# A change to a kernel

A Trainium2 kernel in Tile for eight cores. Each change is traced through the code before it is run; then its result is given, and at the end why.

## The inputs

From the reference program:

~~~python
kernel_name = 'mk_xattn_ffn_d1_seqx_r4_75c39f'
~~~

The reference program's inputs, by name, type and shape, before any split over the cores:

~~~text
x: bfloat16 [8, 256, 512]
ctx_2048: bfloat16 [8, 256, 512]
L0_xattn_theta_w: bfloat16 [128, 256]
L0_xattn_theta_b: bfloat16 [128]
L0_xattn_phi_w: bfloat16 [128, 256]
L0_xattn_phi_b: bfloat16 [128]
L0_xattn_g_w: bfloat16 [128, 256]
L0_xattn_g_b: bfloat16 [128]
L0_xattn_ln_gamma: bfloat16 [128, 512]
L0_xattn_ln_beta: bfloat16 [128, 512]
L0_xattn_out_w: bfloat16 [256, 128]
L0_xattn_out_b: bfloat16 [256]
L0_ffn_gate_w: bfloat16 [32, 512]
L0_ffn_w_gate: bfloat16 [32, 512, 192]
L0_ffn_w_up: bfloat16 [32, 512, 192]
L0_ffn_w_down: bfloat16 [32, 192, 512]
~~~

## The kernel

This version passes the check below. Lines that stand in the diff are not repeated here, as marked.

~~~python
import numpy as np
import concourse.bass as bass
import concourse.tile as tile
from concourse import mybir
from concourse.dve_ops import TENSOR_SCALAR_MUL_SAT, TENSOR_TENSOR_REDUCE
BF = mybir.dt.bfloat16
F16 = mybir.dt.float16
F32 = mybir.dt.float32
I32 = mybir.dt.int32
ACT = mybir.ActivationFunctionType
ALU = mybir.AluOpType
AX = mybir.AxisListType
PE = mybir.EngineType.PE
ACTE = mybir.EngineType.Activation
DVE = mybir.EngineType.DVE
BFMAX = 3.3895313892515355e38
CORES = ("core_a", "core_b", "hbm")
NE = 32
NS = 2048
WIN = 256
EPS = 1e-5
def input_shard_spec():
    return {"x": (CORES, None, None), "ctx_2048": (CORES, None, None)}
def _load(nc, ap, engine, lo, hi):
    return nc.values_load(
        ap, engines=[engine], min_val=lo, max_val=hi,
        skip_runtime_bounds_check_because="counts of a one-hot mask over 256 tokens, 8 per token",
    )
def kernel(tc, ins, outs):
    nc = tc.nc
    out = outs[0]
    x_d, c_d = ins["x"], ins["ctx_2048"]
    wg_d, wu_d, wd_d = ins["L0_ffn_w_gate"], ins["L0_ffn_w_up"], ins["L0_ffn_w_down"]
    p = np.arange(128)
    ident_np = np.eye(128, dtype=np.float16)
    tri = np.zeros((128, 2, 256), np.float16)
    idn2 = np.zeros((128, 2, 256), np.float16)
    for t in range(2):
        tri[:, t, :] = (t * 128 + p)[:, None] < np.arange(256)[None, :]
        idn2[:, t, :] = (t * 128 + p)[:, None] == np.arange(256)[None, :]
    tri32 = (np.arange(32)[:, None] < np.arange(32)[None, :]).astype(np.float16)
    negs = -np.arange(NS, dtype=np.float16)[None, :]
    iota = np.broadcast_to(np.arange(NS, dtype=np.float16), (32, NS)).copy()
    c_tri = nc.inline_tensor(np.concatenate([tri.reshape(128, 512), idn2.reshape(128, 512)], 1), name="c_tri")
    c_tri32 = nc.inline_tensor(tri32, name="c_tri32")
    c_negs = nc.inline_tensor(negs, name="c_negs")
    c_io256 = nc.inline_tensor(np.broadcast_to(np.arange(WIN, dtype=np.float16), (128, WIN)).copy(), name="c_io256")
    c_iota = nc.inline_tensor(iota, name="c_iota")
    c_id = nc.inline_tensor(ident_np, name="c_id")
# ... lines 50 to 56 stand in the diff
        c_sb = ct([128, 2, 512], BF, "c_sb")
        nc.sync.dma_start(out=x_sb[:], in_=x_d[0].rearrange("(t p) f -> p t f", p=128))
        nc.scalar.dma_start(out=c_sb[:], in_=c_d[0].rearrange("(t p) f -> p t f", p=128))
        id16 = ct([128, 128], F16, "id16")
        nc.sync.dma_start(out=id16[:], in_=c_id[:, :])
        wraw = ct([128, 3, 256], BF, "wraw")
        for i, nm in enumerate(("phi", "theta", "g")):
            nc.scalar.dma_start(out=wraw[:, i, :], in_=ins[f"L0_xattn_{nm}_w"][:, :])
        owraw = ct([128, 2, 128], BF, "owraw")
        nc.scalar.dma_start(out=owraw[:], in_=ins["L0_xattn_out_w"].rearrange("(t p) l -> p t l", p=128))
        gwraw = ct([32, 512], BF, "gwraw")
        nc.scalar.dma_start(out=gwraw[:], in_=ins["L0_ffn_gate_w"][:, :])
        bias_bf = ct([128, 5], BF, "bias_bf")
        for i, nm in enumerate(("theta_b", "phi_b", "g_b")):
            nc.gpsimd.dma_start(out=bias_bf[:, i:i + 1], in_=ins[f"L0_xattn_{nm}"].rearrange("(p o) -> p o", o=1))
        for t in range(2):
            nc.gpsimd.dma_start(out=bias_bf[:, 3 + t:4 + t],
                                in_=ins["L0_xattn_out_b"][t * 128:(t + 1) * 128].rearrange("(p o) -> p o", o=1))
        gam = ct([128, 512], BF, "gam")
        bet = ct([128, 512], BF, "bet")
        nc.scalar.dma_start(out=gam[:], in_=ins["L0_xattn_ln_gamma"][:, :])
        nc.scalar.dma_start(out=bet[:], in_=ins["L0_xattn_ln_beta"][:, :])
        tri_sb = ct([128, 2, 2, 256], F16, "tri_sb")
        nc.gpsimd.dma_start(out=tri_sb[:].rearrange("p a t f -> p (a t f)"), in_=c_tri[:, :])
        tri32_sb = ct([32, 32], F16, "tri32_sb")
        nc.gpsimd.dma_start(out=tri32_sb[:], in_=c_tri32[:, :])
        E_sb = ct([33, NS], F16, "E_sb")
        iota_sb = ct([32, NS], F16, "iota_sb")
        nc.gpsimd.dma_start(out=E_sb[32:33, :], in_=c_negs[:, :])
        nc.gpsimd.dma_start(out=iota_sb[:], in_=c_iota[:, :])
        io256 = ct([128, WIN], F16, "io256")
        nc.gpsimd.dma_start(out=io256[:], in_=c_io256[:, :])
        ones16 = ct([128, 1], F16, "ones16")
        nc.vector.memset(ones16[:], 1.0)
        onesf = ct([128, 128], F32, "onesf")
# ... lines 92 to 97 stand in the diff
        nc.vector.tensor_copy(out=bias[:], in_=bias_bf[:])
        idb = ct([128, 128], BF, "idb")
        nc.vector.tensor_copy(out=idb[:], in_=id16[:])
# ... lines 101 to 118 stand in the diff
        WT = ct([32, 256], F16, "WT")
        noff = ct([32, 4], F32, "noff")
        n16 = ct([32, 1], F16, "n16")
        tbl = ct([1, 64], I32, "tbl")
        with tc.sbuf_pool(name="att", bufs=1) as att, tc.psum_pool(name="aps", bufs=4) as aps, \
                tc.psum_pool(name="apt", bufs=2) as apt, tc.sbuf_pool(name="awk", bufs=2) as awk:
            wT = att.tile([128, 3, 2, 128], BF, name="wT")
            pt = apt.tile([128, 1024], BF, name="ptr", tag="ptr")
            for i in range(3):
                for k in range(2):
                    j = 2 * i + k
                    nc.tensor.transpose(pt[:, j * 128:(j + 1) * 128], wraw[:, i, k * 128:(k + 1) * 128], idb[:])
            nc.vector.tensor_copy(out=wT[:].rearrange("p a b c -> p (a b c)"), in_=pt[:, 0:768])
            owT = att.tile([128, 256], BF, name="owT")
            gwT = att.tile([128, 4, 32], BF, name="gwT")
            pt = apt.tile([128, 1024], BF, name="ptr2", tag="ptr")
            for t in range(2):
                nc.tensor.transpose(pt[:, t * 128:(t + 1) * 128], owraw[:, t, :], idb[:])
            for k in range(4):
                nc.tensor.transpose(pt[:, 256 + k * 32:288 + k * 32], gwraw[:, k::4], idb[0:32, 0:32])
# ... lines 139 to 148 stand in the diff
                st = awk.tile([128, 6], F32, name="st")
                mv = awk.tile([128, 2], F32, name="mv")
                nc.vector.bn_stats(out=st[:], in_=x_sb[:, t, :])
                nc.vector.bn_aggr(out=mv[:], in_=st[:])
                rs = rstd_of(mv[:, 1:2], "rs1")
                nc.vector.tensor_scalar(out=xn[:, t, :], in0=x_sb[:, t, :], scalar1=mv[:, 0:1], scalar2=rs[:],
                                        op0=ALU.subtract, op1=ALU.mult)
            th = att.tile([128, 512], F16, name="th")
            ph = att.tile([128, 512], F16, name="ph")
            ps = aps.tile([128, 512], F32, name="ps", tag="ps")
            for k in range(2):
                nc.tensor.matmul(ps[:], lhsT=wT[:, 1, k, :], rhs=c_sb[:, k, :], start=(k == 0), stop=(k == 1))
            nc.scalar.activation(out=th[:], in_=ps[:], func=ACT.Identity, bias=bias[:, 0:1])
            ps = aps.tile([128, 512], F32, name="ps", tag="ps")
            for k in range(2):
                nc.tensor.matmul(ps[:], lhsT=wT[:, 0, k, :], rhs=xn[:, k, :], start=(k == 0), stop=(k == 1))
            nc.vector.tensor_scalar(out=ph[:], in0=ps[:], scalar1=bias[:, 1:2], scalar2=None, op0=ALU.add)
            g_sb = att.tile([128, 4, 128], F16, name="g_sb")
            ps = aps.tile([128, 512], F32, name="ps", tag="ps")
            for s in range(4):
                for k in range(2):
                    nc.tensor.matmul(ps[:, s * 128:(s + 1) * 128], lhsT=xn[:, k, s * 128:(s + 1) * 128],
                                     rhs=wT[:, 2, k, :], start=(k == 0), stop=(k == 1))
            nc.scalar.activation(out=g_sb[:].rearrange("p a b -> p (a b)"), in_=ps[:], func=ACT.Copy)
            xc = att.tile([128, 2, 512], F32, name="xc")
            for t in range(2):
                nc.vector.scalar_tensor_tensor(out=xc[:, t, :], in0=x_sb[:, t, :], scalar=bias[:, 3 + t:4 + t],
                                               in1=c_sb[:, t, :], op0=ALU.add, op1=ALU.add)
            tx = att.tile([128, 512], F32, name="tx")
            PT = att.tile([128, 4, 512], F16, name="PT")
            stx = att.tile([128, 4, 6], F32, name="stx")
            pstx = aps.tile([128, 512], F32, name="pstx", tag="pstx", bufs=1)
            for t in range(4):
                sl = slice(t * 128, (t + 1) * 128)
                ps = aps.tile([128, 512], F32, name="ps", tag="ps")
                nc.tensor.matmul(ps[:], lhsT=th[:, sl], rhs=ph[:], start=True, stop=True)
                nm = awk.tile([128, 1], F32, name="nm")
                sm = awk.tile([128, 1], F32, name="sm")
                nc.vector.tensor_reduce(out=nm[:], in_=ps[:], axis=AX.X, op=ALU.max, negate=True)
                P = awk.tile([128, 512], F16, name="P")
                nc.scalar.activation(out=P[:], in_=ps[:], func=ACT.Exp, bias=nm[:], accum_out=sm[:])
                nc.vector.reciprocal(out=sm[:], in_=sm[:])
                nc.vector.tensor_scalar(out=P[:], in0=P[:], scalar1=sm[:], scalar2=None, op0=ALU.mult)
                pt = apt.tile([128, 4, 128], F16, name="ptp", tag="ptr")
                for s in range(4):
                    nc.tensor.transpose(pt[:, s, :], P[:, s * 128:(s + 1) * 128], id16[:])
                nc.vector.tensor_copy(out=PT[:, :, sl], in_=pt[:])
                for s in range(4):
                    nc.tensor.matmul(pstx[:, sl], lhsT=g_sb[:, s, :], rhs=PT[:, s, sl], start=(s == 0), stop=(s == 3))
                nc.scalar.activation(out=tx[:, sl], in_=pstx[:, sl], func=ACT.Identity, bias=bias[:, 2:3])
                nc.vector.bn_stats(out=stx[:, t, :], in_=tx[:, sl])
            mv = awk.tile([128, 2], F32, name="mvx")
            nc.vector.bn_aggr(out=mv[:], in_=stx[:].rearrange("p a b -> p (a b)"))
            nc.vector.scalar_tensor_tensor(out=mv[:, 1:2], in0=mv[:, 0:1], scalar=mv[:, 0:1], in1=mv[:, 1:2],
                                           op0=ALU.mult, op1=ALU.add)
            psm = apt.tile([128, 2], F32, name="psm", tag="ptr")
            nc.tensor.matmul(psm[:], lhsT=onesf[:], rhs=mv[:], start=True, stop=True)
            mq = awk.tile([128, 2], F32, name="mq")
            nc.vector.tensor_copy(out=mq[:], in_=psm[:])
            nv = awk.tile([128, 1], F32, name="nv")
            nc.vector.scalar_tensor_tensor(out=nv[:], in0=mq[:, 0:1], scalar=mq[:, 0:1], in1=mq[:, 1:2],
                                           op0=ALU.mult, op1=ALU.subtract)
            nc.vector.tensor_scalar(out=nv[:], in0=nv[:], scalar1=-1.0, scalar2=None, op0=ALU.mult)
            rs = rstd_of(nv[:], "rsx")
            h = att.tile([128, 512], F16, name="h")
            nc.vector.scalar_tensor_tensor(out=tx[:], in0=tx[:], scalar=mq[:, 0:1], in1=gam[:],
                                           op0=ALU.subtract, op1=ALU.mult)
            nc.vector.scalar_tensor_tensor(out=tx[:], in0=tx[:], scalar=rs[:], in1=bet[:],
                                           op0=ALU.mult, op1=ALU.add)
            nc.vector.tensor_scalar(out=h[:], in0=tx[:], scalar1=0.0, scalar2=None, op0=ALU.max)
            xnT = att.tile([128, 4, 256], F16, name="xnT")
            for t in range(2):
                ps = aps.tile([128, 512], F32, name="ps", tag="ps")
                nc.tensor.matmul(ps[:], lhsT=owT[:, t * 128:(t + 1) * 128], rhs=h[:], start=True, stop=True)
                nc.vector.tensor_tensor(out=x2[:, t, :], in0=ps[:], in1=xc[:, t, :], op=ALU.add)
                st = awk.tile([128, 6], F32, name="st")
                mv2 = awk.tile([128, 2], F32, name="mv")
# ... lines 226 to 236 stand in the diff
                    nc.tensor.matmul(pl[:], lhsT=xnT[:, k, t * 128:(t + 1) * 128], rhs=gwT[:, k, :],
                                     start=(k == 0), stop=(k == 3))
                lg = awk.tile([128, 32], F32, name="lg")
                nc.vector.tensor_copy(out=lg[:], in_=pl[:])
                m8 = awk.tile([128, 8], F32, name="m8")
                nc.vector.max(out=m8[:], in_=lg[:])
                rep = awk.tile([128, 32], F32, name="rep")
                nc.vector.match_replace(out=rep[:], in_to_replace=m8[:], in_values=lg[:], imm_value=-3e38)
                nc.vector.tensor_scalar(out=M16[:, t, :], in0=rep[:], scalar1=-1e38, scalar2=None, op0=ALU.is_lt)
                nmx = awk.tile([128, 1], F32, name="nmx")
                nc.vector.tensor_scalar(out=nmx[:], in0=m8[:, 0:1], scalar1=-1.0, scalar2=None, op0=ALU.mult)
                ex = awk.tile([128, 32], F32, name="ex")
                ssum = awk.tile([128, 2], F32, name="ssum")
                nc.scalar.activation(out=ex[:], in_=lg[:], func=ACT.Exp, bias=nmx[:], accum_out=ssum[:, 0:1])
                nc.vector.tensor_tensor(out=ex[:], in0=ex[:], in1=M16[:, t, :], op=ALU.mult)
                nc.vector.tensor_reduce(out=ssum[:, 1:2], in_=ex[:], axis=AX.X, op=ALU.add)
                nc.vector.scalar_tensor_tensor(out=ssum[:, 0:1], in0=ssum[:, 0:1], scalar=1e-9, in1=ssum[:, 1:2],
                                               op0=ALU.mult, op1=ALU.max)
                nc.vector.reciprocal(out=ssum[:, 1:2], in_=ssum[:, 0:1])
                nc.vector.tensor_scalar(out=W16[:, t, :], in0=ex[:], scalar1=ssum[:, 1:2], scalar2=None, op0=ALU.mult)
        with tc.sbuf_pool(name="moe", bufs=1) as moe, tc.sbuf_pool(name="mwk", bufs=2) as mwk:
            yT = moe.tile([128, 4, NS + WIN], BF, name="yT")
            PTw = moe.tile([128, 16, 256], F16, name="PTw")
            pos = moe.tile([128, 2, NE], F32, name="pos")
            with tc.psum_pool(name="tps", bufs=2) as tps:
                pa = tps.tile([32, 256], F32, name="pa", tag="a")
                pb = tps.tile([32, 256], F32, name="pb", tag="a")
                pc = tps.tile([32, 256], F32, name="pc", tag="a")
                pn = tps.tile([32, 1], F32, name="pn", tag="b")
                po = tps.tile([32, 1], F32, name="po", tag="b")
                pr = tps.tile([1, 64], F32, name="pr", tag="b")
                pp = tps.tile([128, 2, NE], F32, name="pp", tag="q")
                for t in range(2):
                    for u in range(2):
                        nc.tensor.matmul(pp[:, t, :], lhsT=tri_sb[:, 0, u, t * 128:(t + 1) * 128], rhs=M16[:, u, :],
                                         start=(u == 0), stop=(u == 1))
                nc.vector.scalar_tensor_tensor(out=pos[:], in0=pp[:], scalar=1.0, in1=M16[:],
                                               op0=ALU.add, op1=ALU.mult)
                nc.vector.tensor_scalar(out=pos[:], in0=pos[:], scalar1=-1.0, scalar2=None, op0=ALU.add)
                for t in range(2):
                    nc.tensor.matmul(pn[:], lhsT=M16[:, t, :], rhs=ones16[:], start=(t == 0), stop=(t == 1))
                for t in range(2):
                    nc.tensor.matmul(pa[:], lhsT=M16[:, t, :], rhs=tri_sb[:, 0, t, :], start=(t == 0), stop=(t == 1))
                for t in range(2):
                    nc.tensor.matmul(pb[:], lhsT=M16[:, t, :], rhs=tri_sb[:, 1, t, :], start=(t == 0), stop=(t == 1))
                nc.vector.tensor_copy(out=n16[:], in_=pn[:])
                nc.vector.tensor_copy(out=noff[:, 0:1], in_=pn[:])
                nc.scalar.activation(out=MT[:], in_=pb[:], func=ACT.Copy)
                nc.tensor.matmul(po[:], lhsT=tri32_sb[:], rhs=n16[:], start=True, stop=True)
                nc.vector.tensor_copy(out=noff[:, 1:2], in_=po[:])
                nc.vector.tensor_scalar(out=noff[:, 2:3], in0=po[:], scalar1=1.0, scalar2=None, op0=ALU.add)
                nc.vector.tensor_tensor(out=noff[:, 3:4], in0=noff[:, 0:1], in1=noff[:, 1:2], op=ALU.add)
                gt = mwk.tile([32, 256], F32, name="gt")
                nc.vector.scalar_tensor_tensor(out=gt[:], in0=pa[:], scalar=noff[:, 2:3], in1=MT[:],
                                               op0=ALU.add, op1=ALU.mult)
                nc.vector.tensor_scalar(out=G_sb[0:32, :], in0=gt[:], scalar1=-1.0, scalar2=None, op0=ALU.add)
                for t in range(2):
                    nc.tensor.matmul(pr[:, 0:32], lhsT=ones16[:], rhs=M16[:, t, :], start=(t == 0), stop=(t == 1))
                nc.vector.tensor_scalar(out=tbl[:, 0:32], in0=pr[:, 0:32], scalar1=1.0, scalar2=None, op0=ALU.max)
                nc.tensor.matmul(pr[:, 32:64], lhsT=n16[:], rhs=tri32_sb[:], start=True, stop=True)
                nc.vector.tensor_copy(out=tbl[:, 32:64], in_=pr[:, 32:64])
                for t in range(2):
                    nc.tensor.matmul(pc[:], lhsT=W16[:, t, :], rhs=tri_sb[:, 1, t, :], start=(t == 0), stop=(t == 1))
                nc.scalar.activation(out=WT[:], in_=pc[:], func=ACT.Copy)
                for c in range(4):
                    cs = slice(c * 512, (c + 1) * 512)
                    ge = mwk.tile([32, 512], F16, name="ge")
                    nc.vector.tensor_scalar(out=ge[:], in0=iota_sb[:, cs], scalar1=noff[:, 1:2], scalar2=None,
# ... lines 305 to 414 stand in the diff
~~~

## The check

Each version is built for the chip and then run in the instruction-level simulator with its race detector on. The run must end, and the outputs must be finite and agree with the reference within bounds. A version can fail by a data race, a semaphore race, a deadlock, NaN or inf, wrong values, a read of memory that it has not written, or a refusal by the build. The simulator fills memory that was never written with NaN and refuses most reads of bytes that still belong to an earlier tile. Tile gives a tile its slot at its first write; tiles of one tag take their slots in the order in which the code first writes them, while other ready work may be reordered; a deadlock over slots is found when the kernel is built.

## Change 1, to the kernel above

~~~diff
--- before.py
+++ after.py
@@ -50,7 +50,7 @@
     import contextlib
     with contextlib.ExitStack() as es:
         const = es.enter_context(tc.sbuf_pool(name="const", bufs=1))
-        wpool = es.enter_context(tc.sbuf_pool(name="wts", bufs=8))
+        wpool = es.enter_context(tc.sbuf_pool(name="wts", bufs=12))
         def ct(shape, dt, name):
             return const.tile(shape, dt, name=name)
         x_sb = ct([128, 2, 512], BF, "x_sb")
@@ -92,6 +92,8 @@
         nc.vector.memset(onesf[:], 1.0 / 128.0)
         epsb = ct([128, 1], F32, "epsb")
         nc.vector.memset(epsb[:], EPS)
+        mhalf = ct([128, 1], F32, "mhalf")
+        nc.vector.memset(mhalf[:], -0.5)
         G_sb = ct([33, 256], F16, "G_sb")
         nc.vector.memset(G_sb[32:33, :], 1.0)
         bias = ct([128, 5], F32, "bias")
@@ -101,18 +103,18 @@
         wgrp = []
         for g in range(NE // 2):
             e0 = 2 * g
-            wgu = wpool.tile([128, 2, 4, 384], BF, name="wgu")
+            wg = wpool.tile([128, 2, 768], BF, name="wg")
+            wu = wpool.tile([128, 2, 768], BF, name="wu")
             wd1 = wpool.tile([128, 2, 512], BF, name="wd1")
             wd2 = wpool.tile([128, 512], BF, name="wd2")
+            nc.sync.dma_start(out=wg[:], in_=wg_d[e0:e0 + 2].rearrange("e (p k) i -> p e (k i)", k=4))
+            nc.sync.dma_start(out=wu[:], in_=wu_d[e0:e0 + 2].rearrange("e (p k) i -> p e (k i)", k=4))
+            nc.sync.dma_start(out=wd1[:], in_=wd_d[e0:e0 + 2, 0:128, :].rearrange("e i h -> i e h"))
             for j in range(2):
-                nc.sync.dma_start(out=wgu[:, j, :, 0:192], in_=wg_d[e0 + j].rearrange("(p k) i -> p k i", k=4))
-                nc.sync.dma_start(out=wgu[:, j, :, 192:384], in_=wu_d[e0 + j].rearrange("(p k) i -> p k i", k=4))
-            nc.gpsimd.dma_start(out=wd1[:], in_=wd_d[e0:e0 + 2, 64:192, :].rearrange("e i h -> i e h"))
-            for j in range(2):
-                nc.gpsimd.dma_start(out=wd2[64 * j:64 * j + 64, :], in_=wd_d[e0 + j, 0:64, :])
-            wgrp.append((wgu, wd1, wd2))
+                nc.sync.dma_start(out=wd2[64 * j:64 * j + 64, :], in_=wd_d[e0 + j, 128:192, :])
+            wgrp.append((wg, wu, wd1, wd2))
         x2 = ct([128, 2, 512], F32, "x2")
-        xn2 = ct([128, 2, 512], F16, "xn2")
+        xn2 = ct([128, 2, 4, 128], F16, "xn2")
         M16 = ct([128, 2, NE], F16, "M16")
         W16 = ct([128, 2, NE], F16, "W16")
         MT = ct([32, 256], F32, "MT")
@@ -139,10 +141,9 @@
             nc.vector.tensor_copy(out=owT[:], in_=pt[:, 0:256])
             nc.vector.tensor_copy(out=gwT[:].rearrange("p a b -> p (a b)"), in_=pt[:, 256:384])
             def rstd_of(var_ap, name):
-                lv = awk.tile([128, 1], F32, name=name + "l")
                 rs = awk.tile([128, 1], F32, name=name + "r")
-                nc.scalar.activation(out=lv[:], in_=var_ap, func=ACT.Ln, bias=epsb[:])
-                nc.scalar.activation(out=rs[:], in_=lv[:], func=ACT.Exp, scale=-0.5)
+                nc.vector.tensor_scalar(out=rs[:], in0=var_ap, scalar1=EPS, scalar2=None, op0=ALU.add)
+                nc.gpsimd.tensor_tensor(out=rs[:], in0=rs[:], in1=mhalf[:], op=ALU.pow)
                 return rs
             xn = att.tile([128, 2, 512], F16, name="xn")
             for t in range(2):
@@ -226,11 +227,12 @@
                 nc.vector.bn_stats(out=st[:], in_=x2[:, t, :])
                 nc.vector.bn_aggr(out=mv2[:], in_=st[:])
                 rs = rstd_of(mv2[:, 1:2], "rs1")
-                nc.vector.tensor_scalar(out=xn2[:, t, :], in0=x2[:, t, :], scalar1=mv2[:, 0:1], scalar2=rs[:],
-                                        op0=ALU.subtract, op1=ALU.mult)
+                nc.vector.tensor_scalar(out=xn2[:, t].rearrange("q k p -> q p k"),
+                                        in0=x2[:, t, :].rearrange("q (p k) -> q p k", k=4), scalar1=mv2[:, 0:1],
+                                        scalar2=rs[:], op0=ALU.subtract, op1=ALU.mult)
                 pt = apt.tile([128, 4, 128], F16, name="ptp", tag="ptr")
                 for k in range(4):
-                    nc.tensor.transpose(pt[:, k, :], xn2[:, t, k::4], id16[:])
+                    nc.tensor.transpose(pt[:, k, :], xn2[:, t, k, :], id16[:])
                 nc.vector.tensor_copy(out=xnT[:, :, t * 128:(t + 1) * 128], in_=pt[:])
                 pl = aps.tile([128, 32], F32, name="pl", tag="ps")
                 for k in range(4):
@@ -305,110 +307,208 @@
                                             op0=ALU.is_ge)
                     nc.vector.scalar_tensor_tensor(out=E_sb[0:32, cs], in0=iota_sb[:, cs], scalar=noff[:, 3:4],
                                                    in1=ge[:], op0=ALU.is_lt, op1=ALU.mult)
-                for j in range(16):
+            fin = moe.tile([128, 2, 512], BF, name="fin")
+            with tc.psum_pool(name="eps", bufs=1) as eps, tc.sbuf_pool(name="hwk", bufs=2) as hwk:
+                xg = eps.tile([128, 4, WIN], F32, name="xg")
+                ABp = [eps.tile([128, 2, WIN], F32, name=f"AB{i}") for i in range(2)]
+                Cp = [eps.tile([128, 2, WIN], F32, name=f"C{i}") for i in range(2)]
+                py = eps.tile([128, 4, WIN], F32, name="py")
+                h2buf = [[moe.tile([128, WIN], BF, name=f"h2_{j}_{b}") for b in range(2)] for j in range(2)]
+                for j in range(2):
+                    for b in range(2):
+                        nc.gpsimd.memset(h2buf[j][b][:], 0.0)
+                sem_y = [tc.alloc_semaphore(f"sem_y{i}") for i in range(2)]
+                wcs = {}
+                def third(g):
+                    wg, wu, _, _ = wgrp[g]
+                    wc = hwk.tile([128, 8, 128], BF, name="wc", bufs=3)
+                    nc.gpsimd.tensor_copy(out=wc[:, :, 0:64],
+                                          in_=wg[:].rearrange("p e (k i) -> p (e k) i", k=4)[:, :, 128:192])
+                    nc.gpsimd.tensor_copy(out=wc[:, :, 64:128],
+                                          in_=wu[:].rearrange("p e (k i) -> p (e k) i", k=4)[:, :, 128:192])
+                    wcs[g] = wc
+                def consts(eng, vals):
+                    rs = {}
+                    for v in vals:
+                        r = eng.alloc_register(f"c{v}_{eng.engine}".replace(".", "_"))
+                        eng.reg_mov(r, v)
+                        rs[v] = r
+                    return rs
+                c_pe = consts(nc.tensor, (1,))
+                c_ac = consts(nc.scalar, (1, 4, WIN))
+                c_dv = consts(nc.vector, (1, 4, WIN, NS + WIN))
+                offs = {}
+                sh = {}
+                def loadm(base, q, engine, lo, hi):
+                    _, vals = nc.values_load_multi_w_load_instructions(
+                        tbl[0:1, base + 4 * q:base + 4 * q + 4], engines=[engine], min_val=lo, max_val=hi,
+                        skip_runtime_bounds_check_because="counts of a one-hot mask over 256 tokens, 8 per token")
+                    return vals
+                def shapes(q):
+                    one = (c_pe[1], c_pe[1])
+                    n = loadm(0, q, PE, 1, WIN)
+                    rg = [nc.tensor.shape_register(4 * (q % 8) + i) for i in range(4)]
+                    nc.tensor.move_shape(rg, [[(c_pe[1], v), one, one, one] for v in n])
+                    n = loadm(0, q, ACTE, 1, WIN)
+                    one = (c_ac[1], c_ac[1])
+                    ra = [nc.scalar.shape_register(8 * (q % 4) + i) for i in range(8)]
+                    for i in range(0, 4, 2):
+                        sp = []
+                        for v in n[i:i + 2]:
+                            sp += [[(c_ac[1], v), one, one, one], [(c_ac[1], v), (c_ac[WIN], c_ac[4]), one, one]]
+                        nc.scalar.move_shape(ra[2 * i:2 * i + 4], sp)
+                    n = loadm(0, q, DVE, 1, WIN)
+                    o = loadm(32, q, DVE, 0, NS)
+                    one = (c_dv[1], c_dv[1])
+                    va = [nc.vector.shape_register(16 * (q % 2) + i) for i in range(12)]
+                    for i in range(4):
+                        nc.vector.move_shape(va[3 * i:3 * i + 3],
+                                             [[(c_dv[1], n[i]), one, one, one],
+                                              [(c_dv[1], n[i]), (c_dv[WIN], c_dv[4]), one, one],
+                                              [(c_dv[1], n[i]), (c_dv[NS + WIN], c_dv[4]), one, one]])
+                        sh[4 * q + i] = (rg[i], ra[2 * i], ra[2 * i + 1], va[3 * i], va[3 * i + 1], va[3 * i + 2])
+                        offs[4 * q + i] = o[i]
+                Pes, xTs, hs = {}, {}, {}
+                def onehot(e):
+                    Pe = hwk.tile([128, 2, WIN], BF, name="Pe", bufs=3)
+                    va = sh[e][3]
+                    for t in range(2):
+                        nc.vector.tensor_scalar(out=Pe[:, t, :].shape_from_register(va),
+                                                in0=io256[:].shape_from_register(va),
+                                                scalar1=pos[:, t, e:e + 1], scalar2=None, op0=ALU.is_equal)
+                    Pes[e] = Pe
+                def gather(e):
+                    rp, ra, rb = sh[e][0:3]
+                    for k in range(4):
+                        for t in range(2):
+                            nc.tensor.matmul(xg[:, k, :].shape_from_register(rp), lhsT=xn2[:, t, k, :],
+                                             rhs=Pes[e][:, t, :].shape_from_register(rp),
+                                             start=(t == 0), stop=(t == 1))
+                    xT = hwk.tile([128, 4, WIN], BF, name="xT", bufs=3)
+                    nc.scalar.activation(out=xT[:].shape_from_register(rb), in_=xg[:].shape_from_register(rb),
+                                         func=ACT.Copy)
+                    xTs[e] = xT
+                def gateup(e):
+                    g, j = divmod(e, 2)
+                    wg, wu, _, _ = wgrp[g]
+                    rp, ra, _, va, _, _ = sh[e]
+                    AB, C = ABp[e % 2 if e < 24 else 0], Cp[0][:, e % 2, :]
+                    rhs = [xTs[e][:, k, :].shape_from_register(rp) for k in range(4)]
+                    for k in range(4):
+                        nc.tensor.matmul(C.shape_from_register(rp), lhsT=wcs[g][:, 4 * j + k, :], rhs=rhs[k],
+                                         start=(k == 0), stop=(k == 3))
+                    for m, w in enumerate((wg, wu)):
+                        for k in range(4):
+                            nc.tensor.matmul(AB[:, m, :].shape_from_register(rp),
+                                             lhsT=w[:, j, k * 192:k * 192 + 128], rhs=rhs[k],
+                                             start=(k == 0), stop=(k == 3))
+                    s1 = hwk.tile([128, WIN], BF, name="s1")
+                    s2 = hwk.tile([128, WIN], BF, name="s2")
+                    h1 = hwk.tile([128, WIN], BF, name="h1")
+                    h2 = h2buf[j][g % 2]
+                    hb = slice(64 * j, 64 * j + 64)
+                    lo, hi = slice(0, 64), slice(64, 128)
+                    nc.scalar.activation(out=s2[hi].shape_from_register(ra),
+                                         in_=C[lo, :].shape_from_register(ra), func=ACT.Silu)
+                    nc.scalar.activation(out=s1[:].shape_from_register(ra),
+                                         in_=AB[:, 0, :].shape_from_register(ra), func=ACT.Silu)
+                    nc.vector.custom_op(TENSOR_TENSOR_REDUCE, out=h2[hb, :].shape_from_register(va),
+                                        in0=s2[hi, :].shape_from_register(va),
+                                        in1=C[hi, :].shape_from_register(va), s1=1.0)
+                    nc.vector.custom_op(TENSOR_TENSOR_REDUCE, out=h1[:].shape_from_register(va),
+                                        in0=s1[:].shape_from_register(va),
+                                        in1=AB[:, 1, :].shape_from_register(va), s1=1.0)
+                    hs[e] = (h1, h2)
+                def down(e):
+                    g, j = divmod(e, 2)
+                    _, _, wd1, wd2 = wgrp[g]
+                    rp = sh[e][0]
+                    h1, h2 = hs[e]
+                    for m in range(4):
+                        ms = slice(m * 128, m * 128 + 128)
+                        nc.tensor.matmul(py[:, m, :].shape_from_register(rp), lhsT=wd1[:, j, ms],
+                                         rhs=h1[:].shape_from_register(rp), start=True, stop=False)
+                        nc.tensor.matmul(py[:, m, :].shape_from_register(rp), lhsT=wd2[:, ms],
+                                         rhs=h2[:].shape_from_register(rp), start=False, stop=True)
+                def evac(e):
+                    vb, vc = sh[e][4:6]
+                    sy = sem_y[e % 2]
+                    with tc.tile_critical(name=f"yt{e}", done={(sy, 1): [yT, py]}):
+                        nc.vector.custom_op(
+                            TENSOR_SCALAR_MUL_SAT,
+                            out=yT[:, 0:4, bass.ds(offs[e], WIN)].shape_from_register(vc),
+                            in0=py[:].shape_from_register(vb), s0=1.0, s1=1.0, imm2=BFMAX).then_inc(sy, 1)
+                def slot_weights(j):
                     js = slice(j * 128, (j + 1) * 128)
-                    q = tps.tile([128, 512], F32, name="q2", tag="q")
+                    q = Cp[1][:].rearrange("p a b -> p (a b)")
                     nc.tensor.matmul(q[:, 0:256], lhsT=E_sb[:, js], rhs=G_sb[:], start=True, stop=True)
                     nc.tensor.matmul(q[:, 256:512], lhsT=E_sb[0:32, js], rhs=WT[:], start=True, stop=True)
                     wx = mwk.tile([128, 256], F16, name="wx")
                     nc.scalar.activation(out=wx[:], in_=q[:, 256:512], func=ACT.Copy)
                     nc.vector.scalar_tensor_tensor(out=PTw[:, j, :], in0=q[:, 0:256], scalar=0.0, in1=wx[:],
                                                    op0=ALU.is_equal, op1=ALU.mult)
-            with tc.psum_pool(name="eps", bufs=2) as eps, \
-                    tc.sbuf_pool(name="hwk", bufs=2) as hwk:
-                h2buf = [[moe.tile([128, WIN], BF, name=f"h2_{j}_{b}") for b in range(2)] for j in range(2)]
-                for j in range(2):
-                    for b in range(2):
-                        nc.gpsimd.memset(h2buf[j][b][:], 0.0)
-                sem_y = [tc.alloc_semaphore(f"sem_y{i}") for i in range(2)]
-                for e in range(NE):
-                    wgu, wd1, wd2 = wgrp[e // 2]
-                    j = e % 2
-                    n_pe = _load(nc, tbl[0:1, e:e + 1], PE, 1, WIN)
-                    n_ac = _load(nc, tbl[0:1, e:e + 1], ACTE, 1, WIN)
-                    n_dv = _load(nc, tbl[0:1, e:e + 1], DVE, 1, WIN)
-                    o_dv = _load(nc, tbl[0:1, 32 + e:33 + e], DVE, 0, NS)
-                    rp = nc.tensor.shape_register(e % 8)
-                    nc.tensor.move_shape([rp], [[(1, n_pe), (1, 1), (1, 1), (1, 1)]])
-                    ra = nc.scalar.shape_register(2 * (e % 8))
-                    rb = nc.scalar.shape_register(2 * (e % 8) + 1)
-                    nc.scalar.move_shape([ra, rb], [[(1, n_ac), (1, 1), (1, 1), (1, 1)],
-                                                    [(1, n_ac), (WIN, 2), (1, 1), (1, 1)]])
-                    va = nc.vector.shape_register(3 * (e % 8))
-                    vb = nc.vector.shape_register(3 * (e % 8) + 1)
-                    vc = nc.vector.shape_register(3 * (e % 8) + 2)
-                    nc.vector.move_shape([va, vb, vc], [[(1, n_dv), (1, 1), (1, 1), (1, 1)],
-                                                        [(1, n_dv), (WIN, 2), (1, 1), (1, 1)],
-                                                        [(1, n_dv), (NS + WIN, 2), (1, 1), (1, 1)]])
-                    Pe = hwk.tile([128, 2, WIN], BF, name="Pe", bufs=3)
+                acc = [ABp[1][:].rearrange("p a b -> p (a b)"), Cp[1][:].rearrange("p a b -> p (a b)")]
+                ys = {}
+                def turn(j):
+                    pt = xg[:, 2 * (j % 2):2 * (j % 2) + 2, :].rearrange("p a b -> p (a b)")
+                    for m in range(4):
+                        nc.tensor.matmul(pt[:, m * 128:(m + 1) * 128], lhsT=yT[:, m, j * 128:(j + 1) * 128],
+                                         rhs=idb[:], start=True, stop=True)
+                    y = mwk.tile([128, 512], BF, name="y")
+                    if j % 2:
+                        nc.scalar.activation(out=y[:], in_=pt, func=ACT.Copy)
+                    else:
+                        nc.vector.tensor_copy(out=y[:], in_=pt)
+                    ys[j] = y
+                def combine(j):
                     for t in range(2):
-                        nc.vector.tensor_scalar(out=Pe[:, t, :], in0=io256[:], scalar1=pos[:, t, e:e + 1],
-                                                scalar2=None, op0=ALU.is_equal)
-                    xT = hwk.tile([128, 4, WIN], BF, name="xT")
-                    for kk in range(2):
-                        xg = eps.tile([128, 2, WIN], F32, name="xg")
-                        for k in range(2):
-                            for t in range(2):
-                                nc.tensor.matmul(xg[:, k, :].shape_from_register(rp), lhsT=xn2[:, t, 2 * kk + k::4],
-                                                 rhs=Pe[:, t, :].shape_from_register(rp), start=(t == 0), stop=(t == 1))
-                        nc.scalar.activation(out=xT[:, 2 * kk:2 * kk + 2, :].shape_from_register(rb),
-                                             in_=xg[:].shape_from_register(rb), func=ACT.Copy)
-                    p1 = eps.tile([128, 2, WIN], F32, name="p1")
-                    p3 = eps.tile([128, WIN], F32, name="p3")
-                    dsts = (p1[:, 0, :], p3[:], p1[:, 1, :])
-                    for m in range(3):
-                        for k in range(4):
-                            nc.tensor.matmul(dsts[m].shape_from_register(rp),
-                                             lhsT=wgu[:, j, k, m * 128:(m + 1) * 128],
-                                             rhs=xT[:, k, :].shape_from_register(rp), start=(k == 0), stop=(k == 3))
-                    s1 = hwk.tile([128, WIN], BF, name="s1")
-                    s2 = hwk.tile([128, WIN], BF, name="s2")
-                    h1 = hwk.tile([128, WIN], BF, name="h1")
-                    h2 = h2buf[j][(e // 2) % 2]
-                    hs = slice(64 * j, 64 * j + 64)
-                    lo, hi = slice(0, 64), slice(64, 128)
-                    for dst, src in ((s2[hi], p1[lo, 0, :]), (s1[lo], p1[hi, 0, :]), (s1[hi], p3[lo, :])):
-                        nc.scalar.activation(out=dst.shape_from_register(ra), in_=src.shape_from_register(ra),
-                                             func=ACT.Silu)
-                    nc.vector.custom_op(TENSOR_TENSOR_REDUCE, out=h2[hs, :].shape_from_register(va),
-                                        in0=s2[hi, :].shape_from_register(va),
-                                        in1=p3[hi, :].shape_from_register(va), s1=1.0)
-                    nc.vector.custom_op(TENSOR_TENSOR_REDUCE, out=h1[:].shape_from_register(va),
-                                        in0=s1[:].shape_from_register(va), in1=p1[:, 1, :].shape_from_register(va),
-                                        s1=1.0)
-                    for mm in range(2):
-                        py = eps.tile([128, 2, WIN], F32, name="py")
-                        for m in range(2):
-                            ms = slice((2 * mm + m) * 128, (2 * mm + m + 1) * 128)
-                            nc.tensor.matmul(py[:, m, :].shape_from_register(rp), lhsT=wd1[:, j, ms],
-                                             rhs=h1[:].shape_from_register(rp), start=True, stop=False)
-                            nc.tensor.matmul(py[:, m, :].shape_from_register(rp), lhsT=wd2[:, ms],
-                                             rhs=h2[:].shape_from_register(rp), start=False, stop=True)
-                        sy = sem_y[mm]
-                        with tc.tile_critical(name=f"yt{e}_{mm}", done={(sy, 1): [yT, py]}):
-                            nc.vector.custom_op(
-                                TENSOR_SCALAR_MUL_SAT,
-                                out=yT[:, 2 * mm:2 * mm + 2, bass.ds(o_dv, WIN)].shape_from_register(vc),
-                                in0=py[:].shape_from_register(vb), s0=1.0, s1=1.0, imm2=BFMAX).then_inc(sy, 1)
-            fin = moe.tile([128, 2, 512], BF, name="fin")
-            every = moe.tile([128, 8, 1024], BF, name="every")
-            with tc.psum_pool(name="cps", bufs=2) as cps, tc.psum_pool(name="acc", bufs=1) as accp:
-                acc = [accp.tile([128, 512], F32, name=f"acc{t}") for t in range(2)]
-                for j in range(16):
-                    pt = cps.tile([128, 4, 128], BF, name="pty")
-                    for m in range(4):
-                        nc.tensor.transpose(pt[:, m, :], yT[:, m, j * 128:(j + 1) * 128], idb[:])
-                    y = mwk.tile([128, 512], BF, name="y")
-                    nc.any.tensor_copy(out=y[:], in_=pt[:].rearrange("p a b -> p (a b)"))
+                        nc.tensor.matmul(acc[t], lhsT=PTw[:, j, t * 128:(t + 1) * 128], rhs=ys[j][:],
+                                         start=(j == 0), stop=(j == 15))
+                for g in range(3):
+                    third(g)
+                with tc.manual_schedule(engines={PE, ACTE, DVE}):
+                    shapes(0)
+                    for e in range(3):
+                        onehot(e)
+                    gather(0)
+                    gather(1)
+                    for e in range(NE):
+                        if e % 4 == 0 and e // 4 + 1 < NE // 4:
+                            shapes(e // 4 + 1)
+                        if e >= 24 and e + 2 < NE:
+                            gather(e + 2)
+                        gateup(e)
+                        if e % 2 == 1 and e // 2 + 3 < NE // 2:
+                            third(e // 2 + 3)
+                        if e >= 1:
+                            down(e - 1)
+                        if e < 24:
+                            gather(e + 2)
+                        if e + 3 < NE:
+                            onehot(e + 3)
+                        if e >= 1:
+                            evac(e - 1)
+                        if 2 <= e < 18:
+                            slot_weights(e - 2)
+                        if e >= 25:
+                            turn(2 * (e - 25))
+                            turn(2 * (e - 25) + 1)
+                            combine(2 * (e - 25))
+                            combine(2 * (e - 25) + 1)
+                    down(NE - 1)
+                    evac(NE - 1)
+                    turn(14)
+                    turn(15)
+                    combine(14)
+                    combine(15)
                     for t in range(2):
-                        nc.tensor.matmul(acc[t][:], lhsT=PTw[:, j, t * 128:(t + 1) * 128], rhs=y[:],
-                                         start=(j == 0), stop=(j == 15))
-                for t in range(2):
-                    nc.vector.tensor_tensor(out=fin[:, t, :], in0=acc[t][:], in1=x2[:, t, :], op=ALU.add)
-            with tc.collective(replica_groups=[list(range(8))], shared_outs=[every[:]], sems=1) as cc:
-                (recv,) = cc.sems
-                cc.remote_dma_broadcast_einops(every[:], fin[:].rearrange("p t f -> p (t f)"), remote_sem=recv,
-                                               repeat="R p f -> S p R f")
-                cc.wait_inc(recv, 16, acquire=[every[:]])
-            nc.sync.dma_start(out=out.rearrange("b (t p) f -> p b t f", p=128),
-                              in_=every[:].rearrange("p b (t f) -> p b t f", t=2))
+                        nc.vector.tensor_tensor(out=fin[:, t, :], in0=acc[t], in1=x2[:, t, :], op=ALU.add)
+            with tc.sbuf_pool(name="xch", bufs=1) as xpool:
+                every = xpool.tile([128, 8, 1024], BF, name="every")
+                with tc.collective(replica_groups=[list(range(8))], shared_outs=[every[:]], sems=1) as cc:
+                    (recv,) = cc.sems
+                    cc.remote_dma_broadcast_einops(every[:], fin[:].rearrange("p t f -> p (t f)"), remote_sem=recv,
+                                                   repeat="R p f -> S p R f")
+                    cc.wait_inc(recv, 16, acquire=[every[:]])
+                nc.sync.dma_start(out=out.rearrange("b (t p) f -> p b t f", p=128),
+                                  in_=every[:].rearrange("p b (t f) -> p b t f", t=2))
~~~

### Trace

1. Hunks in order.
   - `wpool` bufs goes 8 to 12.
   - New const tile `mhalf`.
   - `wgu` splits into `wg`, `wu`; `wd1` takes rows 0:128, `wd2` rows 128:192; all of these loads go on `nc.sync`. `xn2` becomes [128,2,4,128].
   - `rstd_of` uses a VectorE add and a GpSimd `pow`.
   - `xn2` is written k-major and transposed from `xn2[:, t, k, :]`.
   - The expert loop becomes staged functions under `tc.manual_schedule`, with PSUM tiles `xg`, `ABp`, `Cp`, `py` (bufs=1), counts loaded four at a time, shape registers indexed by `q`, `sem_y[e % 2]`, and the combine interleaved from e=25. `every` moves to pool `xch`.

2. Does SBUF still fit? One weight slot is 3072+3072+2048+1024 = 9216 B, so 12 take 110592 B. The constants come to about 31 KB. `moe` is yT 18432, PTw 8192, pos 256, fin 2048, h2 2048. `mwk` is about 7 KB. `hwk` is Pe 3072, xT 6144, wc 6144, s1/s2/h1 3072. The sum is near 198 KB against about 208 KiB (212992 B), leaving roughly 15 KB. `every` (16384 B) comes after `hwk` (18432 B) closes. It fits.

3. PSUM: `xg` is 4096 B, two banks; `ABp` two, `Cp` two, `py` two: eight banks. `tps` closes before `eps` opens, and `slot_weights` has moved out of it. Exactly full.

4. Weight layout. `"e (p k) i -> p e (k i)"` puts row 4p+k at partition p. `xn2[:, t].rearrange("q k p -> q p k")` receives element 4p+k at [k, p]. `gateup` uses `k * 192:k * 192 + 128` for columns 0:128, and `third` copies columns 128:192 of gate and up into the halves of `wc`. So C's low half is gate, its high half up. `h2[hb, :]` meets `wd2[64 * j:...]`, rows 128:192, and `h1` meets rows 0:128. The other half of `h2buf[j][b]` stays at the memset zero. The arithmetic agrees.

5. `rstd_of`: `mhalf` is memset before use, the operands are [128,1] fp32 in SBUF, and no GpSimd operand is in PSUM. The Trainium skill does not say whether GpSimd has `pow`; no printed line refutes it.

6. Accumulation bits. The Trainium skill's PSUM page says a first matmul clears the bits of the whole 2 KiB bank on the quadrants it writes. Are two groups open in one bank? `gather` finishes t=0,1 for each k before the next k; `AB` finishes m=0 before m=1; `C` finishes its four k before the next expert; `py` finishes each m. `acc[0]` is all of `ABp[1]`, unused by gateup from e=24 (`ABp[e % 2 if e < 24 else 0]`). `acc[1]` is all of `Cp[1]`, last used by `slot_weights` at e=17. Combining starts at e=25. No group is cut.

7. Slots and cycles. At trip e, PE does gateup(e), down(e-1), gather(e+2); VectorE does its gateup part, onehot(e+3), evac(e-1). Pe(e+3) replaces Pe(e), already gathered. xT(e+2) replaces xT(e-1), used by gateup(e-1). h1(e) replaces h1(e-2), used by down(e-2) in trip e-1. wc of group e//2+3 follows the last gateup of group e//2. down(e) needs evac(e-1), which is issued a trip earlier. Weight group 12 needs group 0, released after down(1) at e=2. No cycle appears.

8. Does `turn` read yT columns before they are written, supposing correct counts? At trip e it reads below 256*(e-24), after evac(0..e-1). The remaining 32-e experts hold at most 256 tokens each, so at least 2048-256*(32-e) = 256*(e-24) columns are filled. At e=31 that is 1792, and at the tail 2048. An empty expert writes one column at its offset, which the next evac overwrites. Covered exactly, provided each evac writes its own count.

9. Does each evac write its own count? The shape registers must survive until their last use.
   - PE: `4 * (q % 8) + i`, q from 0 to 7, never reused.
   - ScalarE: `8 * (q % 4) + i`; shapes(q+1) reuses those of q-3, long finished.
   - VectorE: `16 * (q % 2) + i`; shapes(q+1) reuses those of q-1.

   `shapes(e // 4 + 1)` stands at the top of trips 0, 4, ..., 24, and `evac(e - 1)` stands later in the same trip.

10. By hand. shapes(0) writes VectorE registers 0 to 11; expert 3 (i=3) holds 9, 10, 11, so `sh[3][4:6]` is (10, 11). Trip 0 runs shapes(1), registers 16 to 27. Trip 4 runs shapes(2): `16 * (2 % 2)` is 0, and i=3 moves the shape of expert 11 into 9, 10, 11. Afterwards, in that same trip, `evac(e - 1)` is evac(3): `vb, vc = sh[e][4:6]` still names registers 10 and 11. They now hold n[11], while `offs[3]` remains expert 3's own offset.

11. Can ordering save it? The move and the evac both belong to VectorE, and DVE is among the engines of `manual_schedule`, with the move written first. The handles in `sh` are register numbers, not copies of the counts. Moreover evac(3) waits for `down(3)`, emitted in trip 4 itself. So evac(3) uses n[11]. The same occurs at trips 8, 12, 16, 20 and 24: experts 7, 11, 15, 19 and 23 take the counts of 15, 19, 23, 27 and 31. Trip 28 calls no `shapes`, so expert 27 is safe.

12. Consequences. Where the foreign count is larger, evac reads `py` past the columns that `down` wrote. These may be stale from an earlier expert, or, past every earlier count, not written under this tile at all. The surplus yT columns are later overwritten by the next expert. Where the foreign count is smaller, columns offs[e]+n_foreign up to offs[e]+n are never written. Neighbours write only their own ranges, apart from a previous over-run. `turn` then reads all 128 columns of its block over these holes. yT sits in a pool opened after `att` closed, so the holes plausibly still hold an earlier tile's bytes, or NaN fill if untouched.

13. How sure is it? Routing counts over 256 tokens vary around 64, and six pairs on each of eight cores would all have to match. A mismatch is practically certain, and so is at least one shortfall.

14. Remaining places. `turn` multiplies bf16 yT by `idb` into fp32 PSUM: a legal matmul, exact. `y` has bufs=2 and two turns precede two combines: enough. `sem_y` alternates by expert, and the `done` entry names both yT and py. `every` is written only through the collective before the output DMA.

15. Weighing. Layout, banks, slots and space hold. The VectorE shape registers are recycled one trip before their last use. The forecast is that the build succeeds and evac moves wrong counts, leading to a read of py or yT bytes not written under that tile. Plain NaN in the output is the next likeliest form, and finite wrong values the third.

Verdict before the run: it reads memory that it has not written, or goes out of bounds (chance of passing: 8 in 100).

### Result

The version read memory that it had not written, or went out of bounds.

~~~text
concourse.bass_interp.WorkerFailure: Worker process crashed during simulation: 1 (exit code 1), 2 (exit code 1), 3 (exit code 1), 4 (exit code 1), 5 (exit code 1), 6 (exit code 1), 7 (exit code 1), 8 (exit code 1)
Worker 1 raised RuntimeError: Attempt to read data for sbuf tensor yT_568 (id: 153) accessed memory that's potentially conflicting with
- wT_313 (line 127, id: 100)
(The other workers' errors are in this exception's `raised`, and on stderr.)
~~~

## Trying a fix

Step 10 found it: evac(3) writes yT with n[11], moved one trip early by shapes(2). A smaller n[11] leaves columns unwritten, so worker 1's read of yT_568 meets bytes still owned by wT_313. The line `if e % 4 == 0` must wait one trip.

~~~diff
--- before.py
+++ after.py
@@ -474,5 +474,5 @@
                     gather(1)
                     for e in range(NE):
-                        if e % 4 == 0 and e // 4 + 1 < NE // 4:
+                        if e % 4 == 1 and e // 4 + 1 < NE // 4:
                             shapes(e // 4 + 1)
                         if e >= 24 and e + 2 < NE:
~~~

Trip 5 moves shapes(2) after evac(3) in trip 4, and likewise at 9 to 25. The next four experts first need shapes at onehot(e + 3) in trips 1 to 25, below the call; gather needs them one trip later. No space or count changes. Coverage of yT is then exact by step 8. The remaining risk is a second fault in the combine or collective that this crash hid. Chance of passing: 84 in 100.

The patched version passed the check.

The pass confirms that the unwritten `yT` columns came from the early shape moves. It does not show which expert left worker 1's hole, nor was the patched version run on a chip. The patch cures the fault. It gives up one trip of lead before `onehot(e + 3)`. "must wait one trip" is too strong, and so is "one trip early": a call after `evac(e - 1)` in the same trip would also precede the group's first use.

## Why change 1 failed

The rule comes from the code: a handle in `sh` is a register, not a copy of a count, so a register may be moved again only after the last instruction that names it. Before the change each expert moved its own registers, `3 * (e % 8)` onward, and used them within its own trip. On a chip the recycled counts would bring stale bytes into the output: harm, by the code; not run.

The trace in hindsight. The forecast was right. Steps 10 and 11 decided it, and step 12 gave the hole in `yT` over an earlier tile's bytes. Step 15 is false in "recycled one trip before their last use": move and last use stand in the same trip, 4, as step 10 had it.

Step 13 rested on a guess about the counts; worker 1's refusal settles that at least one shortfall occurred there. Step 5 left GpSimd `pow` open; the patched version keeps that line, so the check accepts it. Step 12's stale read of `py` is not shown by the printed message. Its phrase that the surplus columns are overwritten "by the next expert" holds only while the surplus is no longer than that expert's count; a longer one reaches into the ranges of later experts. The runs showed no second fault.

To carry over. When a software-pipelined loop sets up rotating shape registers for a later group, compare the point of the new move with the last delayed use of the old group, here `evac(e - 1)` in the next group's first trip.
